# A change to a kernel

A Trainium2 kernel in raw Bass for eight cores. Each change is traced through the code before it is run; then its result is given, and at the end why.

## The inputs

From the reference program:

~~~python
kernel_name = 'mk_recurrent_d2_jaxref_r8_0f5d6e'
~~~

The reference program's inputs, by name, type and shape, before any split over the cores:

~~~text
L0_attn_x: float32 [2, 1024, 128]
L0_attn_w_qkv: float32 [384, 128]
L0_attn_w_out: float32 [128, 128]
L0_attn_b_out: float32 [128]
L0_ffn_gamma1: float32 [128]
L0_ffn_Wq: float32 [128, 128]
L0_ffn_bq: float32 [128]
L0_ffn_Wdown: float32 [128, 64]
L0_ffn_bdown: float32 [64]
L0_ffn_Wup: float32 [64, 256]
L0_ffn_bup: float32 [256]
L0_ffn_Wo: float32 [128, 128]
L0_ffn_bo: float32 [128]
L0_ffn_gamma2: float32 [128]
L0_ffn_Wg: float32 [128, 8]
L0_ffn_bg: float32 [8]
L0_ffn_We: float32 [8, 128, 128]
L1_attn_Wq: float32 [128, 128]
L1_attn_Aq: float32 [128, 8]
L1_attn_Bq: float32 [8, 128]
L1_attn_Wk: float32 [128, 128]
L1_attn_Ak: float32 [128, 8]
L1_attn_Bk: float32 [8, 128]
L1_attn_Wv: float32 [128, 128]
L1_attn_Av: float32 [128, 8]
L1_attn_Bv: float32 [8, 128]
L1_attn_Wp: float32 [128, 128]
L1_ffn_ln1_g: float32 [128]
L1_ffn_ln1_b: float32 [128]
L1_ffn_w1: float32 [512, 128]
L1_ffn_b1: float32 [512]
L1_ffn_ln2_g: float32 [512]
L1_ffn_ln2_b: float32 [512]
L1_ffn_w2: float32 [128, 512]
L1_ffn_b2: float32 [128]
~~~

## The kernel

This version passes the check below. Parts that the changes do not touch are left out, as marked.

~~~python
import concourse.bass as bass
from concourse import mybir
from contextlib import ExitStack
F32 = mybir.dt.float32
BF16 = mybir.dt.bfloat16
ALU = mybir.AluOpType
ACT = mybir.ActivationFunctionType
AX = mybir.AxisListType
NCORES = 8
B, N, D, H = 2, 1024, 128, 16
HD = D // H
P = 128
NT = N // P
PIECES = 2
QT = PIECES
TP = NT // PIECES
# ... lines 17 to 26 left out
BANK = 512
LIN = BANK // (D + H)
PARTS = 3
BLOCK = PARTS * HD
ROW_ALIBI = PARTS * BLOCK
ROW_MAX = ROW_ALIBI + PARTS
ROWS = ROW_MAX + 2 * PARTS
PASSES = [(0, 0, True), (1, 0, False), (1, 1, True)]
UNITS = len(PASSES) * H
OCT = 8
# ... lines 37 to 44 left out
A_IDENT, A_LIN, A_WQ, A_MASK, A_PICK = 0, P, P + 3 * D, P + 4 * D, P + 4 * D + H
# ... lines 46 to 53 left out
M_IDENT, M_KQ, M_QK = 0, P, P + MASKED
M_COLS = M_QK + W
BIAS_ROWS = 32 * (PARTS - 1) + 1
def need(eng, sem, n):
    if n > 0:
        eng.wait_ge(sem, n)
def mixer_kernel(nc, a, out):
    with ExitStack() as c:
        def sb(name, shape, dt=F32):
            return c.enter_context(nc.sbuf_tensor(name, shape, dt))
        def sem(name):
            return c.enter_context(nc.semaphore(name))
# ... lines 66 to 68 left out
        split_q = nc.dram_tensor("split_q", [QT, PARTS, PARTS, D, P], BF16, kind="Internal").ap()
        split_k = nc.dram_tensor("split_k", [PIECES, PARTS, D, W], BF16, kind="Internal").ap()
# ... lines 71 to 82 left out
        ident = w_a[:, A_IDENT:A_IDENT + P]
# ... lines 84 to 86 left out
        ident_bf = masks[:, M_IDENT:M_IDENT + P]
# ... lines 88 to 144 left out
        parts_q = sb("parts_q", [P, PARTS, QT * P], BF16)
        parts_k = sb("parts_k", [P, PIECES, PARTS, W], BF16)
        b_qkv = sb("b_qkv", [P, 3 * D + E])
        qa = sb("qa", [ROWS, QT, H, P], BF16)
# ... lines 149 to 155 stand in the diff
        rd = sb("rd", [P, H])
        o_first = sb("o_first", [P, H, OUT])
        o_both = sb("o_both", [P, H, OUT])
        o_sb = sb("o_sb", [P, QT, D])
# ... lines 160 to 167 left out
        hmv = sb("hmv", [P, QT, 2])
        hve = sb("hve", [P, QT])
        hrstd = sb("hrstd", [P, QT])
# ... lines 171 to 191 left out
        s_bank = (p_S[:, 0:BANK], p_S[:, BANK:2 * BANK])
        m_bank = (p_M[:, 0:BANK], p_M[:, BANK:2 * BANK])
        x_in = [sem(f"x_in{i}") for i in range(2)]
        wa_in, bq_in, lin_in, wb_in, wc_in, ops_in = sem("wa_in"), sem("bq_in"), sem("lin_in"), sem("wb_in"), sem("wc_in"), sem("ops_in")
        set_ok, set_vg, bias_ok = sem("set_ok"), sem("set_vg"), sem("bias_ok")
        prep_ps, prep_ok, bias_tok, g2_ok, gains_ok = (
            sem("prep_ps"), sem("prep_ok"), sem("bias_tok"), sem("g2_ok"), sem("gains_ok"))
        bns, bna, ve_ok, vr_ok, root = sem("bns"), sem("bna"), sem("ve_ok"), sem("vr_ok"), sem("root")
        nm_ok, nmr_ok, nmr1_ok = sem("nm_ok"), sem("nmr_ok"), sem("nmr1_ok")
        xs_first, xs_ok, xs_T, xT_ok = sem("xs_first"), sem("xs_ok"), sem("xs_T"), sem("xT_ok")
        lq_ps, lkv_ps, mn_ok, ex_ok, ql_ok, vl_ok, kv_ps, bd_ok = (sem(n) for n in (
            "lq_ps", "lkv_ps", "mn_ok", "ex_ok", "ql_ok", "vl_ok", "kv_ps", "bd_ok"))
        nd_ps, den_ok, rden_ok, lin_ok, lin_T_ps, linT_ok, so_ps, so_ok = (sem(n) for n in (
            "nd_ps", "den_ok", "rden_ok", "lin_ok", "lin_T_ps", "linT_ok", "so_ps", "so_ok"))
        projB, qkv_ok, p1_ok, s1_ok, mx_ok, sub_ok, exp_ok, sum_ok, rs_ok, p2_ok, or_ok, on_ok = (sem(n) for n in (
            "projB", "qkv_ok", "p1_ok", "s1_ok", "mx_ok", "sub_ok", "exp_ok", "sum_ok", "rs_ok", "p2_ok", "or_ok", "on_ok"))
        on_T, oT_ok, x2_ps, x2T_ok, ss_ok, r2_ok, root1 = (sem(n) for n in (
            "on_T", "oT_ok", "x2_ps", "x2T_ok", "ss_ok", "r2_ok", "root1"))
        gl_ps, moe_ok, lg_ok, nmx_ok, ge_ok, gr_ok, gc_ok, x2_back, x2_ok, em_ok, acc_ok, th_ok, gate_ok, sg_ok, x1_ok = (
            sem(n) for n in ("gl_ps", "moe_ok", "lg_ok", "nmx_ok", "ge_ok", "gr_ok", "gc_ok",
                             "x2_back", "x2_ok", "em_ok", "acc_ok", "th_ok", "gate_ok", "sg_ok", "x1_ok"))
        w1_v, w1_ps, w1_s = sem("w1_v"), sem("w1_ps"), sem("w1_s")
        st1, ve1_ok, xs1_ok, xs1_T, x1T_ok, v_ps, vg_ok = (sem(n) for n in (
            "st1", "ve1_ok", "xs1_ok", "xs1_T", "x1T_ok", "v_ps", "vg_ok"))
        kq_ps, part1, rest_ok, part2, part3 = (sem(n) for n in ("kq_ps", "part1", "rest_ok", "part2", "part3"))
        stored_q = [sem(f"stored_q{i}") for i in range(QT)]
        stored_k = [sem(f"stored_k{i}") for i in range(PIECES)]
        rows_q = [sem(f"rows_q{i}") for i in range(QT)]
        rows_k = [[sem(f"rows_k{i}_{g}") for g in range(NQ)] for i in range(PIECES)]
# ... lines 221 to 227 stand in the diff
        mall_ok, fac_d, fac_ok, both_ok = sem("mall_ok"), sem("fac_d"), sem("fac_ok"), sem("both_ok")
        of_ps, of_ok, sp_ps, sgy_ok, y1_ok, out_done = (sem(n) for n in (
            "of_ps", "of_ok", "sp_ps", "sgy_ok", "y1_ok", "out_done"))
        scale = float(HD) ** -0.5
        EARLY, LATE, L1W, OPS = 3, 2, 3, 4 + TP
# ... lines 233 to 238 left out
        FIRST_U = 14
        FFN = 2
# ... lines 241 to 245 left out
        def t_group(t):
            return [t < hi for _, hi in T_GROUPS].index(True)
# ... lines 248 to 254 left out
        def split_bank(n):
            return (p_B if n == K1 else s_bank[1])[:, 0:split_width(n)]
        BANK_ORDER = []
        for u in range(UNITS):
            BANK_ORDER.append(("unit", u))
            if u > 0 and u % OCT == 0:
                BANK_ORDER.append(("maxima", u // OCT - 1))
        BANK_ORDER.append(("maxima", UNITS // OCT - 1))
# ... lines 263 to 269 stand in the diff
                before, j = BANK_ORDER[k - 2]
# ... lines 271 to 277 stand in the diff
        @block.sync
        def _(sp):
            x_d = a["x"].rearrange("(k p) d -> p k d", p=P)
            first = GROUPS[0][1]
            sp.dma_start(x_sb[:, 0:first, :], x_d[:, 0:first, :]).then_inc(x_in[0], 16)
            sp.dma_start(down[:], a["down"]).then_inc(wa_in, 16)
            sp.dma_start(x_sb[:, first:NT, :], x_d[:, first:NT, :]).then_inc(x_in[1], 16)
            sp.wait_ge(wa_in, 16 * EARLY)
            sp.wait_ge(x_in[1], 16)
            sp.dma_start(w_b[:], a["w_b"]).then_inc(wb_in, 16)
            sp.dma_start(b_row[:], a["b_row"]).then_inc(wb_in, 16)
            sp.dma_start(w_c[:], a["w_c"]).then_inc(wc_in, 16)
            sp.dma_start(lora[:].rearrange("p a n -> p (a n)"), a["lora"]).then_inc(wc_in, 16)
            sp.dma_start(b_ffn[:], a["b_ffn"].partition_broadcast(P)).then_inc(wc_in, 16)
            masks_d = a["masks"].bitcast(BF16)
            sp.dma_start(ident_bf, masks_d[:, 0:P]).then_inc(ops_in, 16)
            for k in range(TP):
                sp.dma_start(mask_kq[:, AT[k]:AT[k] + WIDTH[k]],
                             masks_d[:, P + k * P + FIRST_Q[k]:P + (k + 1) * P]).then_inc(ops_in, 16)
            sp.dma_start(mask_qk, masks_d[:, P + W:P + 2 * W]).then_inc(ops_in, 16)
            sp.dma_start(ka[ROW_ALIBI:ROWS], a["k_rows"].bitcast(BF16)).then_inc(ops_in, 16)
            sp.dma_start(qa[ROW_ALIBI:ROW_MAX].rearrange("r q h t -> r (q h t)"),
                         a["q_rows"].bitcast(BF16).rearrange("r h n -> r (h n)")).then_inc(ops_in, 16)
            def store_query(qt, part):
                sp.wait_ge((part1, part2, part3)[part], 2 * qt + 1)
                for copy in range(PARTS):
                    sp.dma_start(split_q[qt, part, copy], parts_q[:, part, rows_at(qt)]).then_inc(stored_q[qt], 16)
            def load_query(qt):
                sp.wait_ge(stored_q[qt], 16 * PARTS * PARTS)
                sp.dma_start(qa[0:ROW_ALIBI, qt].rearrange("r h t -> r (h t)"),
                             split_q[qt].rearrange("a c (d h) t -> (a c d) (h t)", d=HD)).then_inc(rows_q[qt], 16)
            def store_key(piece, part):
                sp.wait_ge((part1, part2, part3)[part], 2 * piece + 2)
                sp.dma_start(split_k[piece, part], parts_k[:, piece, part]).then_inc(stored_k[piece], 16)
            def load_key(piece, g):
                sp.wait_ge(stored_k[piece], 16 * PARTS)
                heads = slice(g * QUAD, (g + 1) * QUAD)
                src = split_k[piece].rearrange("a (d h) t -> (a d) h t", d=HD)[:, heads].rearrange("r h t -> r (h t)")
                for block in range(PARTS):
                    dst = ka[block * BLOCK:(block + 1) * BLOCK, piece, heads].rearrange("r h t -> r (h t)")
                    sp.dma_start(dst, src).then_inc(rows_k[piece][g], 16)
            def maxima_rows(oct_):
# ... lines 320 to 328 stand in the diff
            def all_stored():
                sp.wait_ge(out_done, 16 * QT)
            out_t = out.rearrange("(k p) d -> p k d", p=P)
            for part in range(PARTS):
                store_query(0, part)
            load_query(0)
            for part in range(PARTS):
# ... lines 336 to 338 left out
            for part in range(PARTS):
# ... lines 340 to 342 left out
            for part in range(PARTS):
# ... lines 344 to 346 left out
            for oct_ in range(1, UNITS // OCT):
                maxima_rows(oct_)
# ... lines 349 to 352 left out
        def _(v):
# ... lines 354 to 359 left out
            def statistics(group):
# ... lines 361 to 369 left out
                if group > 0:
                    nc.vector.tensor_scalar(nm[:, lo:hi], mv[:, lo:hi, 0], -1.0, None, ALU.mult).then_inc(nm_ok, 1)
# ... lines 372 to 374 left out
                nc.vector.tensor_tensor(vr[:, lo:hi], vr[:, lo:hi], mv[:, lo:hi, 1], ALU.mult).then_inc(vr_ok, 1)
                v.wait_ge(vr_ok, 3 * group + 2)
                nc.vector.tensor_scalar(vr[:, lo:hi], vr[:, lo:hi], RMS_EPS, None, ALU.add).then_inc(vr_ok, 1)
            def normalise(t):
                v.wait_ge(root, 1)
                nc.vector.tensor_scalar(xs[:, t, :], x_sb[:, t, :], mv[:, t, 0:1], rstd[:, t:t + 1],
                                        ALU.subtract, ALU.mult).then_inc(xs_first, 1)
            def fold_weights():
                v.wait_ge(wa_in, 16 * EARLY)
                g1 = cols[:, V_G1:V_G1 + 1]
                nc.vector.tensor_scalar(g2_root[:], cols[:, V_G2:V_G2 + 1], float(D) ** 0.5, None, ALU.mult).then_inc(g2_ok, 1)
                nc.vector.tensor_copy(b_down_rep[:], down[:, 3 * D:3 * D + 1].broadcast_to([L, P])).then_inc(prep_ok, 1)
                nc.vector.tensor_scalar(w_ffn[:, 0:D], w_a[:, A_WQ:A_WQ + D], g1, scale, ALU.mult, ALU.mult).then_inc(prep_ok, 1)
            by_place = lambda ap: ap.rearrange("p (g d) -> p d g", d=HD)
            def folded_weights():
                g1 = cols[:, V_G1:V_G1 + 1]
                v.wait_ge(prep_ps, 1)
                nc.vector.tensor_scalar(w_ffn[:, D:2 * D], p_B[:, 0:D], g1, None, ALU.mult).then_inc(prep_ok, 1)
                nc.vector.tensor_scalar(w_ffn[:, 2 * D:3 * D].rearrange("p (d g) -> p d g", d=HD),
                                        by_place(p_B[:, D:2 * D]), g1, None, ALU.mult).then_inc(prep_ok, 1)
            def token_bias():
                v.wait_ge(bq_in, 16)
                nc.vector.tensor_scalar(b_tok[:, 0:D], b_qkv[:, 0:D], scale, None, ALU.mult).then_inc(bias_tok, 1)
# ... lines 398 to 411 left out
            def key_value_sums():
                v.wait_ge(kv_ps, 1)
                nc.vector.tensor_copy(kv_sum[:], m_bank[1][:, D:D + 1]).then_inc(bd_ok, 1)
                nc.vector.tensor_tensor(bdks[:, 0:D].rearrange("p (h m) -> p h m", m=HD),
                                        m_bank[1][:, 0:D].rearrange("p (h m) -> p h m", m=HD),
                                        head_mask.unsqueeze(2).broadcast_to([P, H, HD]), ALU.mult).then_inc(bd_ok, 1)
                v.wait_ge(bd_ok, 1)
                nc.vector.tensor_scalar(bdks[:, D:D + H], head_mask, kv_sum[:], None, ALU.mult).then_inc(bd_ok, 1)
            def output_bias_parts():
# ... lines 421 to 423 left out
                for part in range(PARTS):
                    row = b_parts[32 * part:32 * part + 1]
                    nc.vector.tensor_copy(row, whole[part].unsqueeze(1).broadcast_to([1, LIN, D])).then_inc(bias_ok, 1)
                    if part + 1 < PARTS:
                        v.wait_ge(bias_ok, 2 * part + 1)
                        nc.vector.tensor_tensor(whole[part + 1], whole[part], row[:, 0], ALU.subtract).then_inc(bias_ok, 1)
                        v.wait_ge(bias_ok, 2 * part + 2)
            def linear_quotients(group):
                lo, hi = LIN_GROUPS[group]
                b, n = group % 2, hi - lo
                nd = s_bank[b][:, 0:n * (D + H)].rearrange("p (j c) -> p j c", c=D + H)
# ... lines 435 to 441 left out
                need(v, so_ps, group - 1)
                for j in range(n):
                    last = nc.vector.tensor_tensor(lin[:, b, j * D:(j + 1) * D].rearrange("p (h m) -> p h m", m=HD),
                                                   nd[:, j, 0:D].rearrange("p (h m) -> p h m", m=HD),
                                                   rden[:, b, j * H:(j + 1) * H].unsqueeze(2).broadcast_to([P, H, HD]),
                                                   ALU.mult)
                last.then_inc(lin_ok, 1)
            def token_qkv(t):
# ... lines 450 to 453 left out
                nc.vector.scalar_tensor_tensor(qkv[:, t % QKV_BUFS, :], p_B[:, 0:3 * D], rms1[:, t:t + 1], b_tok[:, 0:3 * D],
                                               ALU.mult, ALU.add).then_inc(qkv_ok, 1)
# ... lines 456 to 458 left out
            def scores_shift(t):
# ... lines 460 to 462 left out
                nc.vector.tensor_tensor(att[:, t % 2, :].rearrange("p (h g) -> p h g", g=H),
                                        c_sc.rearrange("p (h g) -> p h g", g=H),
                                        mx[:, t % 2, :].unsqueeze(2).broadcast_to([P, H, H]),
                                        ALU.subtract).then_inc(sub_ok, 1)
# ... lines 467 to 478 left out
            def normalise_heads(t):
                v.wait_ge(or_ok, 2 * t + 2)
                v.wait_ge(rs_ok, t + 1)
                need(v, on_T, t - 1)
                nc.vector.tensor_tensor(o_n[:, t % 2, :].rearrange("p (h d) -> p h d", d=HD),
                                        o_ps.rearrange("p (h d) -> p h d", d=HD),
                                        rsum[:, t % 2, :].unsqueeze(2).broadcast_to([P, H, HD]),
                                        ALU.mult).then_inc(on_ok, 1)
            def gate_logits(t):
# ... lines 488 to 490 left out
                nc.vector.scalar_tensor_tensor(lg[:, t % 2, :], c_g, rms2[:, t:t + 1], b_tok[:, 3 * D:3 * D + E],
                                               ALU.mult, ALU.add).then_inc(lg_ok, 1)
# ... lines 493 to 495 left out
            def gate_factor(t):
# ... lines 497 to 499 left out
                need(v, em_ok, t - 1)
                nc.vector.tensor_scalar(wg[:, t % 2, :], ge[:, t % 2, :], gr[:, t % 2, :], rms2[:, t:t + 1],
                                        ALU.mult, ALU.mult).then_inc(gc_ok, 1)
            def combine(t):
                v.wait_ge(em_ok, t + 1)
                v.wait_ge(x2_ok, t + 1)
                need(v, vg_ok, t)
                nc.vector.tensor_reduce(c_acc, em[:, t % 2, :, :], AX.X, ALU.add).then_inc(acc_ok, 1)
            def silu(t):
                v.wait_ge(th_ok, t + 1)
                nc.vector.scalar_tensor_tensor(c_acc, th[:, t % 2, :], 1.0, c_acc, ALU.add, ALU.mult).then_inc(gate_ok, 1)
            def gated(t):
                v.wait_ge(so_ok, t // LIN + 1)
                v.wait_ge(gate_ok, t + 1)
                nc.vector.tensor_tensor(c_acc, so[:, t, :], c_acc, ALU.mult).then_inc(sg_ok, 1)
# ... lines 515 to 524 left out
            def shift1(t):
                v.wait_ge(root1, t + 1)
                nc.vector.tensor_scalar(nmr1[:, t:t + 1], mv1[:, t, 0:1], rstd1[:, t:t + 1], -1.0,
                                        ALU.mult, ALU.mult).then_inc(nmr1_ok, 1)
# ... lines 529 to 532 left out
            def layer1_weights():
                w_qkv = w_c[:, C_QKV:C_QKV + 3 * D]
                v.wait_ge(w1_ps, 1)
                nc.vector.tensor_scalar(mean[:], p_X[:, 0:2], 1.0 / (D * HID), 1e-5, ALU.mult, ALU.max).then_inc(w1_v, 1)
                v.wait_ge(w1_ps, 2)
                nc.vector.scalar_tensor_tensor(w_qkv, p_F[:, 0:3 * D], 2.0, w_qkv, ALU.mult, ALU.add).then_inc(w1_v, 1)
                v.wait_ge(w1_v, 2)
                nc.vector.reciprocal(inv[:], mean[:]).then_inc(w1_v, 1)
            def ternary_weights():
# ... lines 542 to 544 left out
                for n in range(2):
                    nc.vector.tensor_scalar(w[n], w[n], inv[:, n:n + 1], ROUND, ALU.mult, ALU.add).then_inc(w1_v, 1)
                v.wait_ge(w1_v, 6)
                nc.vector.tensor_scalar(both, both, ROUND, -1.0, ALU.subtract, ALU.max).then_inc(w1_v, 1)
                v.wait_ge(w1_v, 7)
                for n in range(2):
                    nc.vector.tensor_scalar(w[n], w[n], 1.0, mean[:, n:n + 1], ALU.min, ALU.mult).then_inc(w1_v, 1)
# ... lines 552 to 555 left out
            def split_rest(n):
                v.wait_ge(part1, n + 1)
                nc.vector.tensor_tensor(split_bank(n), split_bank(n), split_parts(n)[:, 0], ALU.subtract).then_inc(rest_ok, 1)
            def split_last(n):
                parts = split_parts(n)
                v.wait_ge(part2, n + 1)
                nc.vector.tensor_tensor(parts[:, 2], split_bank(n), parts[:, 1], ALU.subtract).then_inc(part3, 1)
            def second_norm_factor():
# ... lines 564 to 566 left out
                nc.vector.tensor_tensor(vr1[:], vr1[:], mv1[:].rearrange("p (q t) c -> p q t c", t=TP)[:, :, 0, 1], ALU.mult).then_inc(vr1_ok, 1)
                v.wait_ge(vr1_ok, 2)
                nc.vector.tensor_scalar(vr1[:], vr1[:], LN_EPS, None, ALU.add).then_inc(vr1_ok, 1)
            def hidden(qt):
# ... lines 571 to 574 left out
                nc.vector.scalar_tensor_tensor(h[:, qt, :], p_X[:], rln1[:, qt:qt + 1],
                                               b_ffn[:, 0:HID], ALU.mult, ALU.add).then_inc(h_ok, 1)
            def hidden_statistics(qt):
                v.wait_ge(gelu_ok, qt + 1)
                nc.vector.bn_stats(hst6[:, qt, :], h[:, qt, :]).then_inc(hst, 1)
                v.wait_ge(hst, 3 * qt + 1)
# ... lines 581 to 590 stand in the diff
                                        b_ffn[:, HID:HID + D].unsqueeze(1).broadcast_to([P, QT, D]),
                                        ALU.add).then_inc(y_ok, 1)
            def silu_y():
                v.wait_ge(thy_ok, 1)
                nc.vector.scalar_tensor_tensor(gy[:], thy[:], 1.0, y_sb[:], ALU.add, ALU.mult).then_inc(gy_ok, 1)
            def maximum(u):
                n, dst = u // H, m[:, u // H, u % H:u % H + 1]
                v.wait_ge(s_ps, u + 1)
                if PASSES[n][2]:
                    v.wait_ge(s1_ok, NT)
                    nc.vector.tensor_tensor_reduce(masked[:, u % 2, :], unit_bank(u), mask_qk, 1.0, LOWEST, ALU.add, ALU.max,
# ... lines 602 to 620 stand in the diff
                v.wait_ge(mall_ok, 1)
                nc.vector.tensor_tensor(fac[:], m[:, 1:3, :], m_all[:].unsqueeze(1).broadcast_to([P, 2, H]),
                                        ALU.subtract).then_inc(fac_d, 1)
            def divide(qt):
# ... lines 625 to 631 left out
                nc.vector.tensor_tensor(o_sb[:, qt, :].rearrange("p (j d) -> p j d", d=HD), ot[:, :, 0:HD],
                                        rd[:].unsqueeze(2).broadcast_to([P, H, HD]), ALU.mult).then_inc(o_norm, 1)
            def outputs(n):
# ... lines 635 to 638 left out
                if n == 1:
                    nc.vector.tensor_tensor(o_first[:], ot, f, ALU.mult).then_inc(both_ok, 1)
                    return
                nc.vector.tensor_tensor(o_both[:], ot, f, ALU.mult).then_inc(both_ok, 1)
                v.wait_ge(both_ok, 2)
                nc.vector.tensor_tensor(o_both[:], o_both[:], o_first[:], ALU.add).then_inc(both_ok, 1)
            def last_x(qt):
                v.wait_ge(sp_ps, qt + 1)
                v.wait_ge(gy_ok, 1)
                nc.vector.scalar_tensor_tensor(sgy[:, qt, :], p_B[:, 2 * P:3 * P], 0.5, gy[:, qt, :],
                                               ALU.mult, ALU.mult).then_inc(sgy_ok, 1)
                v.wait_ge(sgy_ok, qt + 1)
                nc.vector.tensor_tensor(sgy[:, qt, :], sgy[:, qt, :], x_sb[:, qt * TP, :], ALU.add).then_inc(y1_ok, 1)
# ... lines 652 to 659 stand in the diff
            statistics(0)
            normalise(0)
            normalise(1)
            fold_weights()
# ... lines 664 to 737 left out
            for e in range(UNITS + 12):
# ... lines 739 to 742 left out
                if e == FFN + 2:
                    hidden(0)
                if e == FFN + 4:
                    hidden(1)
# ... lines 747 to 755 stand in the diff
                    silu_y()
                u = FIRST_U + e
# ... lines 758 to 764 stand in the diff
                if e == 34:
                    last_x(0)
                if e == 42:
# ... lines 768 to 772 left out
        def _(pe):
# ... lines 774 to 779 left out
            def transposes(group):
                need(pe, xT_ok, group)
                lo, hi = T_GROUPS[group]
                for t in range(lo, hi):
# ... lines 784 to 787 left out
                    nc.tensor.transpose(p_X[:, (t - lo) * P:(t - lo + 1) * P], xs[:, t, :], ident).then_inc(xs_T, 1)
            def linear_projections(chunk):
                pe.wait_ge(xT_ok, chunk + 2)
                pe.wait_ge(lin_in, 16)
                need(pe, ql_ok, 2 * chunk)
                need(pe, vl_ok, chunk)
# ... lines 794 to 806 left out
            def linear_numerators(group):
                lo, hi = LIN_GROUPS[group]
                pe.wait_ge(bd_ok, 3)
                need(pe, so_ok, group - 1)
                for t in range(lo, hi):
                    last = nc.tensor.matmul(s_bank[group % 2][:, (t - lo) * (D + H):(t - lo + 1) * (D + H)],
                                            ql_T[:, rows_at(t)], bdks[:], start=True, stop=True)
                last.then_inc(nd_ps, 1)
            def linear_transposes(group):
                lo, hi = LIN_GROUPS[group]
                pe.wait_ge(lin_ok, group + 1)
                for j in range(hi - lo):
                    last = nc.tensor.transpose(s_bank[group % 2][:, j * P:(j + 1) * P],
                                               lin[:, group % 2, j * D:(j + 1) * D], ident)
                last.then_inc(lin_T_ps, 1)
            def linear_output(group):
# ... lines 823 to 825 left out
                pe.wait_ge(bias_ok, 2 * PARTS - 1)
                nc.tensor.matmul(s_bank[group % 2][:, 0:(hi - lo) * D], ones_bf[:],
                                 b_parts[:, 0:hi - lo, :].rearrange("p j d -> p (j d)"), start=True, stop=False)
                for j in range(hi - lo):
                    last = nc.tensor.matmul(s_bank[group % 2][:, j * D:(j + 1) * D], lin[:, group % 2, j * P:(j + 1) * P],
                                            w_b[:, B_WOUT:B_WOUT + D], start=False, stop=(j == hi - lo - 1))
                last.then_inc(so_ps, 1)
            def project(t):
                pe.wait_ge(xT_ok, t_group(t) + 1)
                pe.wait_ge(prep_ok, 4)
                need(pe, qkv_ok, t)
                need(pe, on_ok, t - 2)
# ... lines 838 to 849 left out
            def transpose_heads(t):
                pe.wait_ge(on_ok, t + 1)
                pe.wait_ge(w1_v, 3)
                need(pe, lg_ok, t)
                need(pe, x2_ok, t)
                nc.tensor.transpose(t_o, o_n[:, t % 2, :], ident).then_inc(on_T, 1)
            def output_projection(t):
# ... lines 857 to 859 left out
                nc.tensor.matmul(t_x2, ident, xT[:, rows_at(t)], start=False, stop=True).then_inc(x2_ps, 1)
# ... lines 861 to 864 left out
            def experts(t):
# ... lines 866 to 868 left out
                need(pe, em_ok, t)
# ... lines 870 to 873 left out
            def back(t):
                pe.wait_ge(x2T_ok, t + 1)
                nc.tensor.transpose(c_x2, x2_T[:, t % 2, :], ident).then_inc(x2_back, 1)
            def sum_scores(t, part):
                pe.wait_ge(p1_ok, 2 * t + part + 1)
                need(pe, sub_ok, t)
                products = prod[:, t % 2, 0, :].rearrange("p (h d g) -> p d h g", h=H, d=HD)
                for d in range(part * HD // 2, (part + 1) * HD // 2):
                    last = nc.tensor.matmul(c_sc.rearrange("p (h g) -> p h g", g=H), ident, products[:, d],
# ... lines 883 to 885 left out
            def transpose1(t):
# ... lines 887 to 889 left out
                need(pe, vg_ok, t)
                nc.tensor.transpose(t_v, xs[:, t, :], ident).then_inc(xs1_T, 1)
# ... lines 892 to 895 left out
            def project_queries(qt):
                pe.wait_ge(so_ok, 2)
                need(pe, part3, 2 * qt)
# ... lines 899 to 901 left out
            def project_keys(piece):
                pe.wait_ge(part3, 2 * piece + 1)
                need(pe, on_ok, NT if piece == 1 else 0)
# ... lines 905 to 917 left out
            def hidden(qt):
# ... lines 919 to 921 left out
                need(pe, h_ok, qt)
                nc.tensor.matmul(p_X[:], x1T[:, rows_at(TP * qt)], w1g[:], start=True, stop=True).then_inc(ph_ok, 1)
            def transpose_hidden(qt):
                pe.wait_ge(h_ok, QT)
                need(pe, hT_ok, qt)
                pe.wait_ge(hn_ok, qt + 1)
                for k in range(HC):
                    last = nc.tensor.transpose(p_X[:, k * P:(k + 1) * P], h[:, qt, k * P:(k + 1) * P], ident)
# ... lines 930 to 937 left out
            def unit_scores(u):
# ... lines 939 to 941 left out
                pe.wait_ge(rows_k[piece][head // QUAD], 16 * PARTS)
                pe.wait_ge(ops_in, 16 * OPS)
                pe.wait_ge(so_ok, len(LIN_GROUPS))
                pe.wait_ge(part3, Q1 + 1)
                wait_bank(pe, "unit", u)
# ... lines 947 to 956 stand in the diff
                rows = ROW_MAX + PARTS * (1 + piece)
                pe.wait_ge(m_in[u // OCT], 16 * PARTS)
                if u < 2:
                    pe.wait_ge(em_ok, NT)
                elif u < SPREAD + 2:
# ... lines 962 to 968 stand in the diff
                    nc.tensor.matmul(e_bank(u)[:, 0:MASKED], ident_bf, mask_kq, start=True, stop=False)
                for k in range(TP):
                    at, wide, first = (AT[k], WIDTH[k], FIRST_Q[k]) if causal else (k * P, P, 0)
# ... lines 972 to 975 left out
            def values(q):
# ... lines 977 to 982 left out
                need(pe, o_evac, q)
# ... lines 984 to 991 left out
            def pick_outputs(q):
# ... lines 993 to 995 left out
                need(pe, o_norm, 1 if n == 1 else 0)
                need(pe, both_ok, 1 if n == 2 else 0)
                nc.tensor.matmul(c_out[:, g * QUAD * OUT:(g + 1) * QUAD * OUT], oT[:, q % 2, :], pick,
                                 start=True, stop=True).then_inc(out_ps, 1)
            def last_transpose(qt):
                pe.wait_ge(o_norm, qt + 1)
                pe.wait_ge(part3, K1 + 1)
                need(pe, of_ok, qt)
                nc.tensor.transpose(p_B[:, P:2 * P], o_sb[:, qt, :], ident).then_inc(of_ps, 1)
            def last_projection(qt):
                pe.wait_ge(of_ok, qt + 1)
                need(pe, sgy_ok, qt)
                nc.tensor.matmul(p_B[:, 2 * P:3 * P], of_T[:, qt, :], w_c[:, C_WP:C_WP + D], start=True, stop=True).then_inc(sp_ps, 1)
            def scores(lo, hi):
                for u in range(lo, hi):
                    unit_scores(u)
                    if u > 0 and u % OCT == 0:
                        transpose_maxima(u // OCT - 1)
# ... lines 1014 to 1084 left out
            for e in range(UNITS + 12):
                if e < UNITS:
                    unit_exponents(e)
                if e >= 5 and (e - 5) % QUAD == 0 and (e - 5) // QUAD < UNITS // QUAD:
                    values((e - 5) // QUAD)
                if e >= 9 and (e - 9) % QUAD == 0 and (e - 9) // QUAD < UNITS // QUAD:
                    pick_outputs((e - 9) // QUAD)
                u = FIRST_U + e
                if u < UNITS:
                    scores(u, u + 1)
                if u == UNITS:
                    transpose_maxima(UNITS // OCT - 1)
                if e in (FFN, FFN + 2):
                    hidden((e - FFN) // 2)
                if e in (FFN + 11, FFN + 13):
                    transpose_hidden((e - FFN - 11) // 2)
                if e == FFN + 15:
# ... lines 1102 to 1108 left out
        def _(s):
# ... lines 1110 to 1121 left out
            def copy_xT(group):
                lo, hi = T_GROUPS[group]
                s.wait_ge(xs_T, hi)
                nc.scalar.copy(xT[:, lo * P:hi * P], p_X[:, 0:(hi - lo) * P]).then_inc(xT_ok, 1)
            def linear_exps(chunk):
                k_ps = p_S[:].rearrange("p (j w d) -> p j w d", j=TP, w=2)
                s.wait_ge(lq_ps, chunk + 1)
                need(s, ql_ok, 2 * chunk)
# ... lines 1130 to 1133 left out
                nc.scalar.copy(vl[:, chunk * TP:(chunk + 1) * TP, 0:D], k_ps[:, :, 1, :]).then_inc(vl_ok, 1)
# ... lines 1135 to 1138 left out
            def copy_linT(group):
                lo, hi = LIN_GROUPS[group]
                s.wait_ge(lin_T_ps, group + 1)
                nc.scalar.copy(lin[:, group % 2, 0:(hi - lo) * P], s_bank[group % 2][:, 0:(hi - lo) * P]).then_inc(linT_ok, 1)
            def keep_so(group):
                lo, hi = LIN_GROUPS[group]
                s.wait_ge(so_ps, group + 1)
                nc.scalar.activation(so[:, lo:hi, :].rearrange("p j d -> p (j d)"), s_bank[group % 2][:, 0:(hi - lo) * D],
# ... lines 1147 to 1156 left out
            def ffn_shifts():
                nc.scalar.copy(be1_rep[:], cols[:, V_LN1B:V_LN1B + 1].broadcast_to([P, P])).then_inc(w1_s, 1)
                s.wait_ge(w1_v, 9)
                nc.scalar.copy(be2_rep[:], cols[:, V_LN2B:V_LN2B + HC].unsqueeze(2).broadcast_to([P, HC, P])).then_inc(w1_s, 1)
# ... lines 1161 to 1170 left out
            def copy_oT(t):
                s.wait_ge(on_T, t + 1)
                need(s, x2_ps, t - 1)
                nc.scalar.copy(o_T[:, t % 2, :], t_o).then_inc(oT_ok, 1)
            def copy_x2T(t):
                s.wait_ge(x2_ps, t + 1)
                need(s, moe_ok, t - 1)
# ... lines 1178 to 1181 left out
                nc.scalar.activation(sq[:], p_F[:, 2 * P:3 * P + 1], ACT.Square, accum_out=ss[:, t:t + 1]).then_inc(ss_ok, 1)
            def keep_x2(t):
                s.wait_ge(x2_back, t + 1)
                need(s, acc_ok, t - 1)
# ... lines 1186 to 1191 stand in the diff
                s.wait_ge(gc_ok, t + 1)
                s.wait_ge(moe_ok, t + 1)
                need(s, acc_ok, t - 1)
# ... lines 1195 to 1198 left out
            def gate_tanh(t):
                s.wait_ge(acc_ok, t + 1)
                need(s, gate_ok, t - 1)
                nc.scalar.activation(th[:, t % 2, :], c_acc, ACT.Tanh, scale=0.5).then_inc(th_ok, 1)
            def copy_x1T(t):
                s.wait_ge(xs1_T, t + 1)
                nc.scalar.copy(x1T[:, rows_at(t)], t_v).then_inc(x1T_ok, 1)
            def copy_values(t):
                s.wait_ge(v_ps, t + 1)
                s.wait_ge(set_vg, 2)
                nc.scalar.copy(vg[:, t, :, 0:HD], c_v.rearrange("p (h d) -> p h d", d=HD)).then_inc(vg_ok, 1)
            def first_part(n):
                s.wait_ge(kq_ps, n + 1)
                nc.scalar.copy(split_parts(n)[:, 0], split_bank(n)).then_inc(part1, 1)
# ... lines 1213 to 1218 stand in the diff
            def copy_hT(qt):
                s.wait_ge(hn_T, qt + 1)
                nc.scalar.copy(hT[:, qt, :], p_X[:]).then_inc(hT_ok, 1)
# ... lines 1222 to 1224 left out
            def exponential(u):
# ... lines 1226 to 1228 left out
                need(s, pv_ps, u // QUAD - 1)
                nc.scalar.activation(pr[:, u % (2 * QUAD), 0:wide], e_bank(u)[:, 0:wide], ACT.Exp).then_inc(e_ok, 1)
            def evacuate(q):
                s.wait_ge(pv_ps, q + 1)
                need(s, out_ps, q - 1)
                nc.scalar.copy(oT[:, q % 2, :], p_F[:, 0:P]).then_inc(o_evac, 1)
# ... lines 1235 to 1237 left out
            def copy_of_T(qt):
                s.wait_ge(of_ps, qt + 1)
                nc.scalar.copy(of_T[:, qt, :], p_B[:, P:2 * P]).then_inc(of_ok, 1)
# ... lines 1241 to 1247 left out
            for n in range(1, STEPS):
# ... lines 1249 to 1266 left out
                if n == 8:
                    second_part(Q0)
                if live(n - 3):
# ... lines 1270 to 1275 stand in the diff
                    copy_x1T(n - 5)
                if live(n - 3):
                    square_x2(n - 3)
# ... lines 1279 to 1300 left out
            first_part(K1)
            second_part(K1)
            for e in range(UNITS + 12):
# ... lines 1304 to 1309 stand in the diff
                    evacuate((e - 6) // QUAD)
                if e in (FFN + 12, FFN + 14):
                    copy_hT((e - FFN - 12) // 2)
                if e == FFN + 17:
# ... lines 1314 to 1320 left out
        def _(g):
# ... lines 1322 to 1325 left out
            def inverse_deviation(group):
# ... lines 1327 to 1333 left out
                nc.gpsimd.tensor_tensor(nmr[:, lo:hi], nm[:, lo:hi], rstd[:, lo:hi], ALU.mult).then_inc(nmr_ok, 1)
# ... lines 1335 to 1338 left out
            def products_qk(t):
                g.wait_ge(qkv_ok, t + 1)
                need(g, s1_ok, t - 1)
# ... lines 1342 to 1344 left out
                for lo in (0, HD // 2):
                    d = slice(lo, lo + HD // 2)
                    nc.gpsimd.tensor_tensor(dst[:, :, d, :], q[:, :, d].unsqueeze(3).broadcast_to([P, H, HD // 2, H]),
                                            k[:, d, :].unsqueeze(1).broadcast_to([P, H, HD // 2, H]), ALU.mult).then_inc(p1_ok, 1)
            def products_av(t, part):
                g.wait_ge(exp_ok, t + 1)
                need(g, or_ok, 2 * (t - 1))
# ... lines 1352 to 1354 left out
                nc.gpsimd.tensor_tensor(prod[:, t % 2, 1, part * HALF:(part + 1) * HALF].rearrange("p (h d g) -> p h d g", g=H, d=HD),
                                        w.unsqueeze(2).broadcast_to([P, half_h, HD, H]),
                                        val.unsqueeze(1).broadcast_to([P, half_h, HD, H]), ALU.mult).then_inc(p2_ok, 1)
# ... lines 1358 to 1363 left out
            def root_second_norm():
                g.wait_ge(vr1_ok, 3)
                nc.gpsimd.tensor_tensor(rln1[:], vr1[:], half[:, 0:QT], ALU.pow).then_inc(r_ln1, 1)
# ... lines 1367 to 1372 stand in the diff
            products_qk(0)
            inverse_rms(1)
            for n in range(1, STEPS):
# ... lines 1376 to 1379 left out
                    root_variance(n - 5)
                if live(n):
                    products_qk(n)
# ... lines 1383 to 1390 stand in the diff
    pieces = [np.arange(N) // W == i for i in range(PIECES)]
    return np.concatenate([np.concatenate([np.flatnonzero(own & p), np.flatnonzero(~own & p)]) for p in pieces])
def constants(core):
# ... lines 1394 to 1405 left out
    for _ in range(PARTS):
        alibi.append(bf16(bias))
        bias = bias - value(alibi[-1])
    alibi = np.stack(alibi).reshape(PARTS, H, PIECES, W).transpose(0, 2, 1, 3)
    own_piece = np.eye(PIECES)[:, None, :, None, None]
    ones = bf16(np.broadcast_to(own_piece, (PIECES, PARTS, PIECES, H, W)).reshape(PIECES * PARTS, PIECES, H, W))
    hidden = np.where(keys[0:W][:, None] > by_tile[0][None, :], -1e30, 0.0)
    return {
# ... lines 1414 to 1416 left out
        "q_rows": bf16(np.ones((PARTS, H, QT * P))),
# ... lines 1418 to 1468 left out
~~~

## The check

Each version is built for the chip and then run in the instruction-level simulator with its race detector on. The run must end, and the outputs must be finite and agree with the reference within bounds. A version can fail by a data race, a semaphore race, a deadlock, NaN or inf, wrong values, a read of memory that it has not written, or a refusal by the build. The simulator fills memory that was never written with NaN and refuses most reads of bytes that still belong to an earlier tile.

## Change 1, to the kernel above

~~~diff
--- before.py
+++ after.py
@@ -149,7 +149,9 @@
         ka = sb("ka", [ROWS, PIECES, H, W], BF16)
         vg = sb("vg", [P, NT, H, 32])
         m = sb("m", [P, len(PASSES), H])
-        mpart = sb("mpart", [OCT, 2, PARTS, P], BF16)
+        mpart = sb("mpart", [P, 2, PARTS, OCT], BF16)
+        mrest = sb("mrest", [P, 2, 2, OCT])
+        mrows = sb("mrows", [PARTS * OCT, 2, P], BF16)
         m_all = sb("m_all", [P, H])
         fac = sb("fac", [P, 2, H])
         oT = sb("oT", [P, 2, P])
@@ -221,7 +223,7 @@
         vr1_ok, r_ln1, ph_ok, h_ok, gelu_ok, hst, r_h, hn_ok, hn_T, hT_ok, y_ps, y_ok, thy_ok, gy_ok = (
             sem(n) for n in ("vr1_ok", "r_ln1", "ph_ok", "h_ok", "gelu_ok", "hst", "r_h", "hn_ok", "hn_T", "hT_ok",
                              "y_ps", "y_ok", "thy_ok", "gy_ok"))
-        s_ps, s_max, mrest_ok, mT_ps, mp_ok = (sem(n) for n in ("s_ps", "s_max", "mrest_ok", "mT_ps", "mp_ok"))
+        s_ps, s_max, mrest_ok, mp_ok, mT_ps, mrow_ok = (sem(n) for n in ("s_ps", "s_max", "mrest_ok", "mp_ok", "mT_ps", "mrow_ok"))
         m_in = [sem(f"m_in{i}") for i in range(UNITS // OCT)]
         e_ps, e_ok, pv_ps, o_evac, out_ps, rd_ok, o_norm = (sem(n) for n in (
             "e_ps", "e_ok", "pv_ps", "o_evac", "out_ps", "rd_ok", "o_norm"))
@@ -263,7 +265,7 @@
         def unit_bank(u):
             return s_bank[BANK_ORDER.index(("unit", u)) % 2]
         def maxima_bank(oct_):
-            return s_bank[BANK_ORDER.index(("maxima", oct_)) % 2][0:OCT, 0:P]
+            return s_bank[BANK_ORDER.index(("maxima", oct_)) % 2][0:PARTS * OCT, 0:P // 2].bitcast(BF16)
         def wait_bank(eng, kind, i):
             k = BANK_ORDER.index((kind, i))
             if k >= 2:
@@ -271,7 +273,7 @@
                 if before == "unit":
                     eng.wait_ge(s_max, j + 1)
                 else:
-                    eng.wait_ge(mp_ok, PARTS * (j + 1))
+                    eng.wait_ge(mrow_ok, j + 1)
         SPREAD = UNITS - H + QUAD
         def e_bank(u):
             return m_bank[u % 2] if u < SPREAD else (m_bank + s_bank)[u % 4]
@@ -320,9 +322,9 @@
                 qt, piece, _ = PASSES[oct_ * OCT // H]
                 lo, row = oct_ * OCT % H, ROW_MAX + piece * PARTS
                 for part in range(PARTS):
-                    sp.wait_ge(mp_ok, 3 * oct_ + part + 1)
+                    sp.wait_ge(mrow_ok, oct_ + 1)
                     sp.dma_start(qa[row + part:row + part + 1, qt, lo:lo + OCT],
-                                 mpart[:, oct_ % 2, part, :]).then_inc(m_in[oct_], 16)
+                                 mrows[part * OCT:(part + 1) * OCT, oct_ % 2, :]).then_inc(m_in[oct_], 16)
             def store_output(qt):
                 sp.wait_ge(y1_ok, qt + 1)
                 sp.dma_start(out_t[:, qt, :], sgy[:, qt, :]).then_inc(out_done, 16)
@@ -581,10 +583,6 @@
                 nc.vector.bn_aggr(hmv[:, qt, :], hst6[:, qt, :]).then_inc(hst, 1)
                 v.wait_ge(hst, 3 * qt + 2)
                 nc.vector.tensor_scalar(hve[:, qt:qt + 1], hmv[:, qt, 1:2], LN_EPS, None, ALU.add).then_inc(hst, 1)
-            def normalise_hidden(qt):
-                v.wait_ge(r_h, qt + 1)
-                nc.vector.tensor_scalar(h[:, qt, :], h[:, qt, :], hmv[:, qt, 0:1], hrstd[:, qt:qt + 1],
-                                        ALU.subtract, ALU.mult).then_inc(hn_ok, 1)
             def keep_y():
                 v.wait_ge(y_ps, 1)
                 nc.vector.tensor_tensor(y_sb[:], p_X[:, 0:QT * D].rearrange("p (s d) -> p s d", d=D),
@@ -602,19 +600,6 @@
                                                    dst).then_inc(s_max, 1)
                 else:
                     nc.vector.tensor_reduce(dst, unit_bank(u), AX.X, ALU.max).then_inc(s_max, 1)
-            def minus_maxima(oct_):
-                mT = maxima_bank(oct_)
-                mp = mpart[:, oct_ % 2]
-                v.wait_ge(mT_ps, oct_ + 1)
-                if oct_ >= 2:
-                    v.wait_ge(m_in[oct_ - 2], 16 * PARTS)
-                nc.vector.tensor_scalar(mp[:, 0, :], mT, -1.0, None, ALU.mult).then_inc(mp_ok, 1)
-                v.wait_ge(mp_ok, 3 * oct_ + 1)
-                nc.vector.scalar_tensor_tensor(mT, mT, -1.0, mp[:, 0, :], ALU.mult, ALU.subtract).then_inc(mrest_ok, 1)
-                v.wait_ge(mrest_ok, oct_ + 1)
-                nc.vector.tensor_copy(mp[:, 1, :], mT).then_inc(mp_ok, 1)
-                v.wait_ge(mp_ok, 3 * oct_ + 2)
-                nc.vector.tensor_tensor(mp[:, 2, :], mT, mp[:, 1, :], ALU.subtract).then_inc(mp_ok, 1)
             def piece_factors():
                 v.wait_ge(s_max, UNITS)
                 nc.vector.tensor_tensor(m_all[:], m[:, 1, :], m[:, 2, :], ALU.max).then_inc(mall_ok, 1)
@@ -652,8 +637,6 @@
             def maxima(lo, hi):
                 for u in range(lo, hi):
                     maximum(u)
-                    if u > 0 and u % OCT == 0:
-                        minus_maxima(u // OCT - 1)
             def ahead(n, place):
                 if (n, place) in AHEAD:
                     maxima(*AHEAD[n, place])
@@ -747,9 +730,6 @@
                 if e == FFN + 7:
                     hidden_statistics(0)
                     hidden_statistics(1)
-                if e == FFN + 8:
-                    normalise_hidden(0)
-                    normalise_hidden(1)
                 if e == FFN + 16:
                     keep_y()
                 if e == FFN + 20:
@@ -758,7 +738,6 @@
                 if u < UNITS:
                     maxima(u, u + 1)
                 if u == UNITS:
-                    minus_maxima(UNITS // OCT - 1)
                     piece_factors()
                 if e == 23:
                     divide(0)
@@ -947,10 +926,10 @@
                 nc.tensor.matmul(unit_bank(u), qa[0:ROW_MAX, qt, head], ka[0:ROW_MAX, piece, head, :],
                                  start=True, stop=True).then_inc(s_ps, 1)
             def transpose_maxima(oct_):
-                n, lo = oct_ * OCT // H, oct_ * OCT % H
-                pe.wait_ge(s_max, OCT * (oct_ + 1))
+                pe.wait_ge(ops_in, 16 * OPS)
+                pe.wait_ge(mp_ok, oct_ + 1)
                 wait_bank(pe, "maxima", oct_)
-                nc.tensor.transpose(maxima_bank(oct_), m[:, n, lo:lo + OCT], ident).then_inc(mT_ps, 1)
+                nc.tensor.transpose(maxima_bank(oct_), mpart[:, oct_ % 2].rearrange("p r j -> p (r j)"), ident_bf).then_inc(mT_ps, 1)
             def unit_exponents(u):
                 n, head = u // H, u % H
                 qt, piece, causal = PASSES[n]
@@ -962,7 +941,7 @@
                     pe.wait_ge(e_ok, u - 1)
                 elif u < SPREAD + 4:
                     pe.wait_ge(s_max, UNITS)
-                    pe.wait_ge(mp_ok, PARTS * UNITS // OCT)
+                    pe.wait_ge(mrow_ok, UNITS // OCT)
                 else:
                     pe.wait_ge(e_ok, u - 3)
                 if causal:
@@ -1186,6 +1165,7 @@
                 nc.scalar.copy(em[:, t % 2, :, E], c_x2).then_inc(x2_ok, 1)
             def gate_exp(t):
                 s.wait_ge(nmx_ok, t + 1)
+                need(s, gc_ok, t - 1)
                 nc.scalar.activation(ge[:, t % 2, :], lg[:, t % 2, :], ACT.Exp, bias=nmx[:, t % 2, :],
                                      accum_out=gs[:, t % 2, :]).then_inc(ge_ok, 1)
             def weigh_experts(t):
@@ -1213,6 +1193,11 @@
             def second_part(n):
                 s.wait_ge(rest_ok, n + 1)
                 nc.scalar.copy(split_parts(n)[:, 1], split_bank(n)).then_inc(part2, 1)
+            def copy_maxima(oct_):
+                s.wait_ge(mT_ps, oct_ + 1)
+                if oct_ >= 2:
+                    s.wait_ge(m_in[oct_ - 2], 16 * PARTS)
+                nc.scalar.copy(mrows[:, oct_ % 2, :], maxima_bank(oct_)).then_inc(mrow_ok, 1)
             def gelu(qt):
                 s.wait_ge(h_ok, qt + 1)
                 nc.scalar.activation(h[:, qt, :], h[:, qt, :], ACT.Gelu).then_inc(gelu_ok, 1)
@@ -1270,6 +1255,8 @@
                     copy_x2T(n - 3)
                 if n == 10:
                     first_part(Q1)
+                if n == 13:
+                    copy_maxima(0)
                 if n == 4:
                     copy_linT(0)
                 if live(n - 5):
@@ -1304,6 +1291,9 @@
                 if e == FFN + 5:
                     gelu(0)
                     gelu(1)
+                u = FIRST_U + e
+                if u <= UNITS and u % OCT == 0:
+                    copy_maxima(u // OCT - 1)
                 if e < UNITS:
                     exponential(e)
                 if e >= 6 and (e - 6) % QUAD == 0 and (e - 6) // QUAD < UNITS // QUAD:
@@ -1367,6 +1357,24 @@
             def root_hidden(qt):
                 g.wait_ge(hst, 3 * qt + 3)
                 nc.gpsimd.tensor_tensor(hrstd[:, qt:qt + 1], hve[:, qt:qt + 1], half[:, 0:1], ALU.pow).then_inc(r_h, 1)
+            def minus_maxima(oct_):
+                n, lo = oct_ * OCT // H, oct_ * OCT % H
+                mp, rest = mpart[:, oct_ % 2], mrest[:, oct_ % 2]
+                g.wait_ge(s_max, OCT * (oct_ + 1))
+                need(g, mT_ps, oct_ - 1)
+                nc.gpsimd.tensor_scalar(rest[:, 0], m[:, n, lo:lo + OCT], -1.0, None, ALU.mult).then_inc(mrest_ok, 1)
+                g.wait_ge(mrest_ok, 4 * oct_ + 1)
+                nc.gpsimd.tensor_copy(mp[:, 0], rest[:, 0]).then_inc(mrest_ok, 1)
+                g.wait_ge(mrest_ok, 4 * oct_ + 2)
+                nc.gpsimd.tensor_tensor(rest[:, 1], rest[:, 0], mp[:, 0], ALU.subtract).then_inc(mrest_ok, 1)
+                g.wait_ge(mrest_ok, 4 * oct_ + 3)
+                nc.gpsimd.tensor_copy(mp[:, 1], rest[:, 1]).then_inc(mrest_ok, 1)
+                g.wait_ge(mrest_ok, 4 * oct_ + 4)
+                nc.gpsimd.tensor_tensor(mp[:, 2], rest[:, 1], mp[:, 1], ALU.subtract).then_inc(mp_ok, 1)
+            def normalise_hidden(qt):
+                g.wait_ge(r_h, qt + 1)
+                nc.gpsimd.tensor_scalar(h[:, qt, :], h[:, qt, :], hmv[:, qt, 0:1], hrstd[:, qt:qt + 1],
+                                        ALU.subtract, ALU.mult).then_inc(hn_ok, 1)
             inverse_deviation(0)
             inverse_rms(0)
             inverse_deviation(1)
@@ -1383,8 +1391,14 @@
                 if live(n - 3):
                     root_square(n - 3)
             root_second_norm()
+            minus_maxima(0)
+            minus_maxima(1)
             root_hidden(0)
             root_hidden(1)
+            normalise_hidden(0)
+            normalise_hidden(1)
+            for oct_ in range(2, UNITS // OCT):
+                minus_maxima(oct_)
 def token_order(core):
     import numpy as np
     own = np.arange(N) % SHARE == core % SHARE
~~~

### Trace

1. The hunks, in order.
- `mpart` becomes [P, 2, PARTS, OCT] bf16, and `mrest` (fp32) and `mrows` [24, 2, 128] bf16 are new.
- Semaphore `mrow_ok` is new.
- `maxima_bank` becomes 24 rows by 64 fp32, viewed as bf16.
- `wait_bank` and `unit_exponents` wait on `mrow_ok` instead of `mp_ok`.
- `maxima_rows` sends `mrows`.
- `minus_maxima` and `normalise_hidden` leave Vector for GpSimd.
- `transpose_maxima` reads `mpart` through `ident_bf`.
- `gate_exp` gains a wait on `gc_ok`.
- Scalar gains `copy_maxima`, called at n == 13 and inside the e loop.
- GpSimd calls the moved functions after its step loop.

2. Shapes. `mpart[:, oct_ % 2].rearrange("p r j -> p (r j)")` is [128, 24], so its transpose is [24, 128]. `[0:PARTS * OCT, 0:P // 2].bitcast(BF16)` is 24 rows of 64 words, that is 128 bf16. Input, identity and output are all bf16. The Trainium skill (PSUM) says that a PE transpose writes the input dtype, and that 2-byte outputs land correctly when unit-step runs have even length and start on a word. Here 128 elements start at a bank start, so both hold. Row r*8+j is part r of head j, and `mrows[part * OCT:(part + 1) * OCT, ...]` picks exactly the 8 rows of that part. The destination stays 1 x 8 x 128.

3. Operands and space. The new GpSimd instructions touch `m`, `mpart`, `mrest`, `h`, `hmv` and `hrstd`, all in SBUF, so the ban on GpSimd in PSUM is respected. Scalar reads bf16 from PSUM and writes SBUF, which is legal. Per partition the old 1536 bytes become 96 + 128 + 512 = 736, so space shrinks.

4. Arithmetic. rest0 = -m, mp0 = bf16(rest0), rest1 = rest0 - mp0, mp1 = bf16(rest1), mp2 = rest1 - mp1. This is the same three-part split as before. Transposing after the split moves bf16 values through an identity, so the parts survive.

5. Do the waits inside `minus_maxima` count correctly? `mrest_ok` rises 4 times per octet (the multiply, a copy, a subtract, a copy) and is awaited at 4*oct+1 to 4*oct+4. For oct 0 that is 1, 2, 3, 4; for oct 2 it is 9 to 12; for oct 5, 21 to 24. Each producer is awaited before its reader, as GpSimd needs. `mp_ok` rises once per octet, and `pe.wait_ge(mp_ok, oct_ + 1)` matches.

6. Could a slot be overwritten early? Octet 2 writes slot 0 of `mpart` after `need(g, mT_ps, 1)`, so transpose 0 has finished. That transpose waited for `mp_ok` 1, so the last read of `mrest` slot 0 is over too. `mrows` slot 0 is rewritten by Scalar after `m_in[0]` reaches 48, when all three row DMAs have landed. Slots are closed on both sides.

7. Who orders the banks? `BANK_ORDER` puts maxima 0 at index 9 and unit 10 at index 11. Unit 10 awaits `mrow_ok` 1, so the Scalar read is done before PE writes that bank. Maxima 0 itself awaits unit 7's maximum, at index 7. Unit 18 at index 20 follows maxima 1 at 18 and awaits `mrow_ok` 2. At the end, units 38 and 39 take the score banks after `s_max` 48 and `mrow_ok` 6. Vector working on the other parity meets another bank.

8. `ident_bf` arrives by DMA. `OPS` = 4 + 4 = 8, and the sync block issues 1 identity, 4 masks, `mask_qk`, `ka` and `qa`, which is 8. The new wait for 128 covers it.

9. Does the e loop deadlock? Scalar calls `copy_maxima` at u = 16, 24, 32, 40, 48, that is e = 2, 10, 18, 26, 34, for octets 1 to 5.
- At e = 2 PE issues unit 16, then transpose 1, needing `mp_ok` 2. GpSimd needs `s_max` 16, which comes at e = 1 on Vector.
- PE's `unit_exponents(2)` needs only `e_ok` 1, from Scalar's e = 0.
- At e = 10, transpose 2 needs GpSimd past `normalise_hidden(1)`, hence `hst` 6, from Vector's e = 9. That follows `gelu` at Scalar's e = 7 and `hidden(1)` on Vector at e = 6. None of these needs e = 10.
- At e = 34, transpose 5 needs `s_max` 48 from e = 33, and `unit_exponents(34)` needs `e_ok` 33 from Scalar's e = 33.
No cycle appears.

10. Can `normalise_hidden` on GpSimd race with anything? It waits for `r_h`, raised by `root_hidden` after `hst` 3*qt+3. That chain includes `bn_stats` of `h`, which itself waited for `gelu_ok`. PE's `transpose_hidden`, at e = 13 and 15, waits for `hn_ok` qt+1 and uses `h` afterwards. GpSimd reaches it after `minus_maxima(1)`, which needs only `s_max` 16. Closed by `g.wait_ge(r_h, qt + 1)`.

11. Does removing the Vector block drop an order elsewhere? Its waits were `mT_ps` and `m_in`. Vector keeps `s_ps` before every bank read, and `m` columns are each written once. GpSimd reads `m` after `s_max`. The new `need(s, gc_ok, t - 1)` in `gate_exp` protects the `ge` slot: `gate_factor(t-2)` is the reader and raises that count. It refers two tiles back, so it brings no cycle with the printed lines.

12. The remaining place is octet 0 in the step loops. `minus_maxima(0)` now comes after every GpSimd step and after `vr1_ok` 3. PE stalls in transpose 0 after unit 8, and at unit 10 until Scalar's n == 13. A cycle would follow if PE issued unit 8 before work that feeds GpSimd's last step (`root_variance(7)` at n = 12), or unit 10 before work Scalar awaits earlier, such as `copy_x1T(7)` at n = 12. `AHEAD`, `STEPS` and the PE step order are left out. Scores start only after `part3` 3, with `first_part(Q1)` at n = 10, so unit 8 falls late. With NT = 8, n == 13 lies beyond the last `copy_x1T`, which suits the placement. The printed lines do not build a cycle.

13. Weighing. No data race, count error or illegal operand was found. The riskiest new access is Scalar's read of the maxima bank into `mrows`, closed by `s.wait_ge(mT_ps, oct_ + 1)` before it and `mrow_ok` in `wait_bank` after it. The remaining risk is a deadlock around octet 0 in lines left out. The forecast is that the version passes.

Verdict before the run: it passes the check (chance of passing: 70 in 100).

### Result

The version passed the check.

## Why change 1 passed

A near version deadlocked:

~~~text
DeadlockException: Deadlock detected!
simulate(): machine quiescent with 15 timeline(s) still parked — deadlock:
  Core 0: PL waits for DVE, DVE waits for PE, PE waits for PL.
  Core 0: PL is stuck at I-3206 (TensorTensor, kernel.py:1366): hst (Sem212) is 0 and must be >= 3. DVE I-828 (BNStats, kernel.py:581) would add 1, but comes 12 instructions after I-806, where DVE is stuck; 5 more instructions would add to it.
  Core 0: D
~~~

From that version to this one:

~~~diff
--- before.py
+++ after.py
@@ -151,5 +151,5 @@
         m = sb("m", [P, len(PASSES), H])
         mpart = sb("mpart", [P, 2, PARTS, OCT], BF16)
-        mrest = sb("mrest", [P, 2, PARTS, OCT])
+        mrest = sb("mrest", [P, 2, 2, OCT])
         mrows = sb("mrows", [PARTS * OCT, 2, P], BF16)
         m_all = sb("m_all", [P, H])
@@ -584,8 +584,4 @@
                 v.wait_ge(hst, 3 * qt + 2)
                 nc.vector.tensor_scalar(hve[:, qt:qt + 1], hmv[:, qt, 1:2], LN_EPS, None, ALU.add).then_inc(hst, 1)
-            def normalise_hidden(qt):
-                v.wait_ge(r_h, qt + 1)
-                nc.vector.tensor_scalar(h[:, qt, :], h[:, qt, :], hmv[:, qt, 0:1], hrstd[:, qt:qt + 1],
-                                        ALU.subtract, ALU.mult).then_inc(hn_ok, 1)
             def keep_y():
                 v.wait_ge(y_ps, 1)
@@ -735,7 +731,4 @@
                     hidden_statistics(0)
                     hidden_statistics(1)
-                if e == FFN + 8:
-                    normalise_hidden(0)
-                    normalise_hidden(1)
                 if e == FFN + 16:
                     keep_y()
@@ -1371,14 +1364,16 @@
                 need(g, mT_ps, oct_ - 1)
                 nc.gpsimd.tensor_scalar(rest[:, 0], m[:, n, lo:lo + OCT], -1.0, None, ALU.mult).then_inc(mrest_ok, 1)
-                g.wait_ge(mrest_ok, 5 * oct_ + 1)
+                g.wait_ge(mrest_ok, 4 * oct_ + 1)
                 nc.gpsimd.tensor_copy(mp[:, 0], rest[:, 0]).then_inc(mrest_ok, 1)
-                g.wait_ge(mrest_ok, 5 * oct_ + 2)
+                g.wait_ge(mrest_ok, 4 * oct_ + 2)
                 nc.gpsimd.tensor_tensor(rest[:, 1], rest[:, 0], mp[:, 0], ALU.subtract).then_inc(mrest_ok, 1)
-                g.wait_ge(mrest_ok, 5 * oct_ + 3)
+                g.wait_ge(mrest_ok, 4 * oct_ + 3)
                 nc.gpsimd.tensor_copy(mp[:, 1], rest[:, 1]).then_inc(mrest_ok, 1)
-                g.wait_ge(mrest_ok, 5 * oct_ + 4)
-                nc.gpsimd.tensor_tensor(rest[:, 2], rest[:, 1], mp[:, 1], ALU.subtract).then_inc(mrest_ok, 1)
-                g.wait_ge(mrest_ok, 5 * oct_ + 5)
-                nc.gpsimd.tensor_copy(mp[:, 2], rest[:, 2]).then_inc(mp_ok, 1)
+                g.wait_ge(mrest_ok, 4 * oct_ + 4)
+                nc.gpsimd.tensor_tensor(mp[:, 2], rest[:, 1], mp[:, 1], ALU.subtract).then_inc(mp_ok, 1)
+            def normalise_hidden(qt):
+                g.wait_ge(r_h, qt + 1)
+                nc.gpsimd.tensor_scalar(h[:, qt, :], h[:, qt, :], hmv[:, qt, 0:1], hrstd[:, qt:qt + 1],
+                                        ALU.subtract, ALU.mult).then_inc(hn_ok, 1)
             inverse_deviation(0)
             inverse_rms(0)
@@ -1398,7 +1393,10 @@
             root_second_norm()
             minus_maxima(0)
+            minus_maxima(1)
             root_hidden(0)
             root_hidden(1)
-            for oct_ in range(1, UNITS // OCT):
+            normalise_hidden(0)
+            normalise_hidden(1)
+            for oct_ in range(2, UNITS // OCT):
                 minus_maxima(oct_)
 def token_order(core):
~~~

The easiest place to break is the order of GpSimd's queue after its step loop. One piece of work there, octet 1, feeds another, `root_hidden(0)`, through PE and Vector. `root_hidden(0)` has `g.wait_ge(hst, 3 * qt + 3)`, and Vector raises `hst` only at e = FFN + 7 = 9. At e = 2 (u = 16) PE enters `transpose_maxima(1)` and waits for `mp_ok` 2, before it issues unit 17.

The line that keeps this right is `minus_maxima(1)` between `minus_maxima(0)` and `root_hidden(0)`. It needs only `s_max` 16, which Vector reaches at e = 1, so PE goes on. Octet 2 is wanted at e = 10, after the statistics of e = 9, so it may stand behind `normalise_hidden(1)`.

The near version ran `minus_maxima(0)`, then both `root_hidden` calls, and only then octet 1. Its message shows PL stuck with `hst` 0 where 3 is needed, DVE stuck 12 instructions before the `BNStats`, and PE waiting for PL. DVE's stuck instruction is likely the maximum of unit 17 and PE's the transpose of octet 1, since the printed part names neither.

The deciding rule, an in-order wait cycle across three queues, comes from the code and the message.

On a chip. No chip run of this version is shown, and a pass in the simulator leaves that open.

The trace in hindsight. The forecast was right. Step 9 decided it, by running PE's e = 2 and e = 10 against GpSimd's work. It did not say that octet 1 must precede `root_hidden(0)`, and step 13 named a Scalar read as the riskiest new access and placed the remaining deadlock risk at octet 0 instead.

False in step 9: "needs only `e_ok` 1". `unit_exponents(2)` also waits for `m_in[0]` at 48. Also false there: "`e_ok` 33 from Scalar's e = 33". The 33rd count comes from `exponential(32)`, at e = 32. Neither makes a cycle. Step 11's "Its waits were `mT_ps` and `m_in`" is incomplete: the removed Vector code also waited for `mp_ok` and `mrest_ok`, and for `r_h` in `normalise_hidden`.

Step 12 rested on left-out lines (`AHEAD`, `STEPS`, PE's step order). Step 7's units 38 and 39 assume QUAD = 4, which is not printed. The pass settles the doubt about octet 0 in the simulator.

To carry over. When work moves onto another engine's in-order queue, find for each moved call the loop trip at which its consumer stalls. Then check that no call ahead of it on that queue waits for something produced behind that stall, later in the same trip or at a later trip.
